# A change to a kernel

A Trainium2 kernel in raw Bass. Each change is traced through the code before it is run; then its result is given, and at the end why.

## The inputs

From the reference program:

~~~python
kernel_name = 'mk_gps_d1_gnn_r8_0906a6'
~~~

The reference program's inputs, by name, type and shape:

~~~text
x: float32 [12500, 256]
src: int32 [212500]
dst: int32 [212500]
L0_gnn_W1: float32 [256, 128]
L0_gnn_b1: float32 [128]
L0_gnn_W2: float32 [128, 256]
L0_gnn_b2: float32 [256]
L0_mix_W_qk: float32 [2, 256, 256]
L0_mix_b_qk: float32 [2, 256]
L0_mix_W_v: float32 [256, 256]
L0_mix_b_v: float32 [256]
L0_mix_gamma: float32 [256]
L0_mix_beta: float32 [256]
L0_ffn_attention_mask: float32 [8, 1, 1, 512]
L0_ffn_wr: float32 [256, 1]
L0_ffn_br: float32 [1]
L0_ffn_w1: float32 [256, 1024]
L0_ffn_b1: float32 [1024]
L0_ffn_w2: float32 [1024, 256]
L0_ffn_b2: float32 [256]
~~~

## The kernel

This version passes the check below. Parts that the changes do not touch are left out, as marked.

~~~python
import concourse.bass as bass
from concourse import mybir
from contextlib import ExitStack
import math
def gps_layer_kernel(nc, x, src, dst, W1, b1, W2, b2, W_qk, b_qk, W_v, b_v, gamma, beta, attention_mask, wr, br,
                     w1, fb1, w2, fb2, out):
    f32, bf16, i32, i16 = mybir.dt.float32, mybir.dt.bfloat16, mybir.dt.int32, mybir.dt.int16
    ALU, ACT, AX = mybir.AluOpType, mybir.ActivationFunctionType, mybir.AxisListType
    ds = bass.ds
    P = 128
    N, D = x.shape
    F = W1.shape[1]
    HID = w1.shape[1]
    E = src.shape[0]
    TILES = math.ceil(N / P)
    LAST = N - (TILES - 1) * P
    KD, KH = D // P, HID // P
    HALF = 8
    PAIR = 2 * HALF
    PAIRS = 4 * math.ceil(math.ceil(E / (PAIR * P)) / 4)
    SUB = 32
    SUBS = P // SUB
    WIN = 12
    UNIT = 2
    OH_BUFS = 4
# ... lines 26 to 31 stand in the diff
    EDGES_IN_LAST = E - (PAIRS - 1) * ROW
    PAD_NODE = TILES * P - 1
    GROUP = 14
    GROUPS = TILES // GROUP
    DEG_GROUPS = 4
# ... lines 37 to 47 stand in the diff
        def sb(name, shape, dt=f32):
            return ctx.enter_context(nc.sbuf_tensor(name, shape, dt))
        def sem(name):
            return ctx.enter_context(nc.semaphore(name))
        table = [nc.dram_tensor(f"table{i}", [TILES * P, F], f32).ap() for i in range(2)]
        base_rows = nc.dram_tensor("base_rows", [TILES * P, D], f32).ap()
        xs = sb("xs", [P, TILES, D])
        acc = sb("acc", [P, TILES + 1, F])
# ... lines 56 to 61 left out
        rstd = sb("rstd", [P, TILES])
        nmr = sb("nmr", [P, TILES])
        dinv = sb("dinv", [P, TILES])
        wts = sb("wts", [P, TILES])
        ctl = sb("ctl", [1, PAIRS + 1, 4], i32)
        gW1 = sb("gW1", [P, KD, F])
# ... lines 68 to 70 left out
        b1row = sb("b1row", [P, F])
# ... lines 72 to 76 left out
        epscol = sb("epscol", [P, 1])
# ... lines 78 to 82 left out
        def carve(*dims, dt=f32, start=None):
            if start is not None:
                at[0] = start
            n = math.prod(dims)
            words = n if dt not in (bf16, i16) else n // 2
            v = arena[:, at[0]:at[0] + words]
            at[0] += words
            assert at[0] <= ARENA, at[0]
            if dt != f32:
                v = v.bitcast(dt)
            names = " ".join("abcd"[:len(dims)])
            sizes = {"abcd"[i]: dims[i] for i in range(len(dims))}
            return v if len(dims) == 1 else v.rearrange(f"p ({names}) -> p {names}", **sizes)
        oh_r = carve(OH_BUFS, LANES, SUB * LANE, dt=bf16, start=0)
        oh_q = carve(OH_BUFS, LANES, WIN * LANE, dt=bf16)
        wide_r = carve(2, HALF, SUB, dt=bf16, start=0)
        wide_q = carve(2, HALF, SUBS * TILES, dt=bf16)
        r16 = carve(CHUNKS, dt=i16)
        q32 = carve(CHUNKS, dt=i16)
        r_of = carve(CHUNKS, dt=bf16)
        q_rel = carve(CHUNKS, dt=bf16)
        r_by_lane = carve(SUB * LANE, dt=bf16)
        q_by_lane = carve(WIN * LANE, dt=bf16)
        xTA = carve(XT_BUFS, D)
        zeros_b = carve(SUBS * TILES + WIN, dt=bf16)
# ... lines 108 to 115 stand in the diff
        ring = carve(2 * PAIR, F, start=0)
        S = carve(2, HALF, P)
        after_S = at[0]
        Wk = carve(KD, D)
        Wv = carve(KD, D)
        Wq = carve(KD, D)
        WqT = carve(KD, D)
        xn = carve(D)
# ... lines 124 to 133 left out
        xnD = gW1[:, :, :].rearrange("p k f -> p (k f)")
# ... lines 135 to 137 left out
        aggs = carve(F)
# ... lines 139 to 153 left out
        before = carve(TILES)
# ... lines 155 to 157 left out
        accf = acc[:, 0:TILES, :].rearrange("p t f -> p (t f)")
        src_rows_i = accf[:, 0:ROW].bitcast(i32)
        src_rows = accf[:, ROW:2 * ROW]
        dst_rows_i = accf[:, 2 * ROW:3 * ROW].bitcast(i32)
        dst_rows = accf[:, 3 * ROW:4 * ROW]
        HG = GROUP // 2
        STEPS = TILES // HG
        acc_slots = TILES * F // (HG * D)
# ... lines 166 to 171 left out
        rrow = accf[0:1, 4 * ROW:4 * ROW + 26 * PAIRS].rearrange("p (r n) -> p r n", r=13)
        low_row = rrow[:, 5, PAIRS:PAIRS + ALL_UNITS]
        low_of = carve(ALL_UNITS, start=ARENA - PAIRS)
        steps32 = carve(SUBS * TILES, start=ARENA - PAIRS - SUBS * TILES)
        stats = sb("stats", [P, 6])
        stats2 = sb("stats2", [P, 2, 6])
        mv = sb("mv", [P, 2])
        bank = [ctx.enter_context(nc.psum_tensor(f"bank{i}", [P, 512], f32)) for i in range(8)]
        visit_sum = [bank[0], bank[1]]
        pT, pK, pE, pG = bank[2], bank[3], bank[4], bank[5]
# ... lines 182 to 188 stand in the diff
        s_pad = sem("edge_padding_set")
        s_dst = sem("dst_rows_loaded")
        s_src = sem("src_rows_loaded")
        s_w1 = sem("W1_loaded")
        s_small = sem("small_inputs_loaded")
        s_const = sem("constants_made")
        s_masks = sem("partition_masks_made")
        s_rowsf = sem("dst_rows_as_float")
# ... lines 197 to 201 left out
        s_mvA = sem("x_stats_ready")
        s_sdA = sem("x_deviation_ready")
        s_mean = sem("W1_column_means_ready")
        s_w1c = sem("W1_centred")
        s_TA = sem("xn_transposed_first_pass")
        s_TAe = sem("xnT_evacuated_first_pass")
        s_hA = sem("h1_ready")
        s_hAe = sem("h1_evacuated")
        s_oh = sem("one_hots_ready")
        s_ohu = sem("one_hots_used")
        s_zero = sem("zeros_made")
        s_deg = sem("degrees_summed")
# ... lines 214 to 220 stand in the diff
        s_issue = sem("gathers_issued")
        s_dve = sem("vector_chain")
        s_bn = sem("x_stats_chain")
        s_passed = sem("waits_passed")
        s_gath = [[sem(f"gathered{h}_{k}") for k in range(HALF // 2)] for h in range(4)]
        s_S = [[sem(f"S_ready{i}_{h}") for h in range(2)] for i in range(2)]
        s_sum = [[sem(f"visit_summed{i}_{h}") for h in range(2)] for i in range(2)]
        s_fl = [[sem(f"visit_added{i}_{h}") for h in range(2)] for i in range(2)]
# ... lines 229 to 277 left out
        table_t = [t.rearrange("(t p) f -> p t f", p=P) for t in table]
# ... lines 279 to 281 left out
        def bc(ap, shape):
            return ap.broadcast_to(shape)
# ... lines 284 to 286 left out
        def control_words(engine_type, g, first, n):
            _, words = nc.values_load_multi_w_load_instructions(
                ctl[0:1, ds(g, 1), first:first + n].rearrange("p a c -> p (a c)"), engines=[engine_type], min_val=0,
# ... lines 290 to 299 left out
        def extra_steps(eng, engine_type, g, word):
            begin = nc.values_load(ctl[0:1, ds(g, 1), 3:4].rearrange("p a c -> p (a c)"), engines=[engine_type],
                                   min_val=0, max_val=2 * (TILES + 1) * PAIRS)
            begin = eng.snap(begin)
            windows = [within(eng, (word >> (8 * h)) & 0xFF, 1, TILES) for h in range(2)]
            return [(begin, windows[0]), (eng.snap(begin + windows[0] + 1), windows[1])]
        @block.sync
        def _(sp):
            sp.wait_ge(s_pad, 2)
            whole = (PAIRS - 1) // 16 * 16
            full = (PAIRS - 1) * ROW
            def load_edges(rows_i, e, landed):
                sp.dma_start(rows_i[0:whole, :], e[0:whole * ROW].rearrange("(p e) -> p e", e=ROW)).then_inc(landed, 16)
                sp.dma_start(rows_i[whole:PAIRS - 1, :],
                             e[whole * ROW:full].rearrange("(p e) -> p e", e=ROW)).then_inc(landed, 16)
                sp.dma_start(rows_i[PAIRS - 1:PAIRS, 0:EDGES_IN_LAST],
                             e[full:E].rearrange("(a e) -> a e", a=1)).then_inc(landed, 16)
            def load_x(g):
                tiles = slice(g * GROUP, min((g + 1) * GROUP, TILES - 1))
                sp.dma_start(xs[:, tiles, :], x_tiles[:, tiles, :]).then_inc(s_x[g], 16)
# ... lines 320 to 322 left out
            for g in range(1, GROUPS):
                load_x(g)
            sp.wait_ge(s_tail_zero, 1)
            sp.dma_start(xs[0:LAST, TILES - 1, :], x[(TILES - 1) * P:N, :]).then_inc(s_xtail, 16)
            sp.dma_start(gW2[:, :], W2).then_inc(s_small, 16)
            sp.dma_start(b1row[:, :], row(b1)).then_inc(s_small, 16)
            sp.dma_start(crow[:, :], row(b2)).then_inc(s_small, 16)
            sp.dma_start(wrrow[:, :], row(wr.rearrange("d o -> (d o)"))).then_inc(s_small, 16)
            sp.dma_start(fb2row[:, :], row(fb2)).then_inc(s_small, 16)
            sp.dma_start(brcol[:, :], row(br)).then_inc(s_small, 16)
            with nc.allow_non_contiguous_dma("per-partition biases"):
                sp.dma_start(fb1col[:, :], fb1.rearrange("(k p) -> p k", p=P)).then_inc(s_small, 16)
                sp.dma_start(sm[:, 8:10], gamma.rearrange("(k p) -> p k", p=P)).then_inc(s_small, 16)
# ... lines 336 to 344 stand in the diff
            sp.wait_ge(s_mixed, 1)
            sp.dma_start(fw1, w1.rearrange("(k p) h -> p k h", p=P)).then_inc(s_fw, 16)
            sp.dma_start(fw2, w2.rearrange("(k p) d -> p k d", p=P)).then_inc(s_fw, 16)
            sp.sem_inc(s_basew, 16)
            with sp.Fori(0, TILES) as t:
                sp.wait_ge(s_base, t + 1)
                sp.dma_start(base_t[:, ds(t, 1), :], base.rearrange("p (a d) -> p a d", a=1)).then_inc(s_basew, 16)
            sp.wait_ge(s_basew, 16 * (TILES + 1))
# ... lines 353 to 375 left out
        def _(pool):
            pool.memset(dst_rows_i[0:PAIRS, EDGES_IN_LAST:ROW], PAD_NODE).then_inc(s_pad, 1)
            pool.memset(src_rows_i[0:PAIRS, EDGES_IN_LAST:ROW], 0).then_inc(s_pad, 1)
            pool.memset(xs[:, TILES - 1, :], 0.0).then_inc(s_tail_zero, 1)
# ... lines 380 to 392 left out
            pool.iota(steps32, [[1, SUBS * TILES]], base=0, channel_multiplier=0,
                      allow_small_or_imprecise_dtypes=True).then_inc(s_const, 1)
            pool.iota(lanes32, [[1, SUB], [0, LANE]], base=0, channel_multiplier=0,
# ... lines 396 to 398 left out
            pool.tensor_scalar(q_by_lane, lanes32[:, 0:WIN * LANE], float(SUB), None, ALU.mult).then_inc(s_const, 1)
# ... lines 400 to 406 left out
            def gather_layer(layer):
                for gg in range(sets):
                    pool.wait_ge(s_idx, layer * sets + gg + 1)
                    for i in range(SETS):
# ... lines 411 to 413 left out
                            for k in range(HALF):
                                c = i * PAIR + h * HALF + k
                                pool.indirect_dma_start(
                                    ring[:, quarter * HALF + k, :], None, table[layer],
                                    bass.IndirectOffsetOnAxis(ap=idx_now[:, gg % 2, c:c + 1], axis=0),
                                ).then_inc(s_gath[quarter][k // 2], 16)
                        if i == 1 and gg + 1 < sets:
# ... lines 421 to 427 stand in the diff
            gather_layer(1)
        @block.scalar
        def _(act):
            act.dma_start(gW1[:, :, :], W1.rearrange("(k p) f -> p k f", p=P)).then_inc(s_w1, 16)
            for e in range(2):
                for b in range(PAIR // 4):
                    i = e * (PAIR // 4) + b
                    act.wait_ge(s_eT, i + 1)
                    view = bank[i % 2][:, 0:4 * PAIRS].rearrange("p (c g) -> p g c", g=PAIRS)
                    to = (dst_of if e == 0 else src_idx)[:, 0:CHUNKS].rearrange("p (g c) -> p g c", c=PAIR)
                    act.activation(to[:, :, 4 * b:4 * b + 4], view, ACT.Copy).then_inc(s_eTe, 1)
            def evacuate_x(n):
                act.wait_ge(s_TA, n + 1)
                if n >= XT_BUFS:
                    act.wait_ge(s_hA, n - XT_BUFS + 1)
# ... lines 443 to 466 stand in the diff
            act.dma_start(bvrow, row(b_v)).then_inc(s_mz, 16)
            def mix(t, n):
                act.wait_ge(s_mG, t + 1)
                act.activation(xn, xs[:, ds(t, 1), :].rearrange("p a d -> p (a d)"), ACT.Identity,
                               bias=nmr[:, ds(t, 1)], scale=rstd[:, ds(t, 1)]).then_inc(s_mxn, 1)
                act.wait_ge(s_mT, t + 1)
                act.activation(xT.rearrange("p k n -> p (k n)"), pT[:, 0:D], ACT.Copy).then_inc(s_mTe, 1)
                act.wait_ge(s_mb, t + 1)
                act.activation(sm[:, 22:24], sm[:, 20:22], ACT.Exp)
                for k in range(KD):
                    last = act.activation(ET[:, k, 0:n], pK[:, k * P:k * P + n], ACT.Exp, bias=sm[:, 24 + k:25 + k],
# ... lines 478 to 480 left out
                act.activation(En.rearrange("p k n -> p (k n)"), pE[:, 0:D], ACT.Copy).then_inc(s_mEe, 1)
            with act.Fori(0, TILES - 1) as t:
                mix(t, P)
            mix(TILES - 1, LAST)
            for i, (dsts, srcs) in enumerate(((GT, pT), (WqT, pK))):
                act.wait_ge(s_m1, i + 1)
                act.activation(dsts.rearrange("p k d -> p (k d)"), srcs[:, :], ACT.Copy).then_inc(s_m2, 1)
            act.wait_ge(s_m3, 2)
            act.activation(sm[:, 34:36], sm[:, 32:34], ACT.Sqrt, bias=epscol[:, 0:1]).then_inc(s_m2, 1)
            act.wait_ge(s_m1, 4)
            act.activation(Pmix[:, :, :].rearrange("p k d -> p (k d)"), pG[:, :], ACT.Copy).then_inc(s_m2, 1)
            act.wait_ge(s_mixed, 1)
            with act.Fori(0, TILES) as t:
                act.activation(xnD, xs[:, ds(t, 1), :].rearrange("p a d -> p (a d)"), ACT.Identity,
                               bias=nmr[:, ds(t, 1)], scale=rstd[:, ds(t, 1)]).then_inc(s_dxn, 1)
                act.wait_ge(s_dT, t + 1)
                act.activation(T3.rearrange("p k n -> p (k n)"), pT[:, 0:3 * P], ACT.Copy).then_inc(s_dTe, 1)
                act.wait_ge(s_var, t + 1)
                act.activation(sm[:, 40:41], mv[:, 1:2], ACT.Sqrt, bias=epscol[:, 0:1]).then_inc(s_sd, 1)
                act.wait_ge(s_lT, t + 1)
                act.activation(T3[:, 0:KD, :].rearrange("p k n -> p (k n)"), pT[:, 0:D], ACT.Copy).then_inc(s_lTe, 1)
                for half in range(2):
                    act.wait_ge(s_h, t * 2 + (half + 1))
                    for k in range(half * (KH // 2), (half + 1) * (KH // 2)):
                        last = act.activation(H[:, k, :], pH[half][:, (k % 4) * P:(k % 4 + 1) * P],
                                              ACT.Gelu_apprx_tanh, bias=fb1col[:, k:k + 1])
                    last.then_inc(s_H, 1)
        @block.tensor
        def _(pe):
            pe.wait_ge(s_const, 5)
            pe.wait_ge(s_w1, 16)
            for k in range(KD):
                last = nc.tensor.matmul(bank[4][:, 0:F], mean_of, gW1[:, k, :], start=(k == 0), stop=(k == KD - 1))
            last.then_inc(s_mean, 1)
            def transpose_edges(e):
                pe.wait_ge((s_rowsf, s_srcf)[e], 1)
                rows = (dst_rows, src_rows)[e]
                for b in range(PAIR // 4):
# ... lines 519 to 521 left out
                    for c in range(4):
                        k = 4 * b + c
                        last = nc.tensor.transpose(bank[i % 2][:, c * PAIRS:(c + 1) * PAIRS],
# ... lines 525 to 528 left out
            for i in range(4):
                last = nc.tensor.transpose(bank[6][0:1, i * P:i * P + PAIRS], rng[0:PAIRS, i:i + 1],
# ... lines 531 to 533 left out
            nc.tensor.matmul(bank[6][:, 0:ALL_UNITS], ones_row, low_row, start=True, stop=True)\
              .then_inc(s_low, 1)
            nc.tensor.matmul(bank[6][:, P:P + 2 * PAIRS], ones_row, rrow[:, 12, :], start=True, stop=True)\
# ... lines 537 to 540 left out
            def transposes_a(n):
                if n % GROUP == 0:
                    pe.wait_ge(s_x[n // GROUP], 16)
                if n == TILES - 1:
                    pe.wait_ge(s_xtail, 16)
                if n >= XT_BUFS:
                    pe.wait_ge(s_TAe, n - XT_BUFS + 1)
                for k in range(KD):
                    last = nc.tensor.transpose(bank[n % XT_BUFS][:, k * P:(k + 1) * P], xs[:, n, k * P:(k + 1) * P],
                                               ident[:, :])
# ... lines 551 to 560 stand in the diff
                first = g * UNITS // 2
                n = ((g + 1) * UNITS - 1) // 2 - first + 1
                _, words = nc.values_load_multi_w_load_instructions(
                    cols_row[0:1, first:first + n], engines=[mybir.EngineType.PE], min_val=0, max_val=(1 << 31) - 1)
                cols = []
                for w in words:
                    w = pe.snap(w)
                    for col in (w & 0xFFF, w >> 12):
                        cols.append(pe.snap(nc.s_assert_within(
                            pe.snap(col), 0, SUBS * TILES - 1,
                            skip_runtime_bounds_check_because="the kernel's own table of columns holds no other")))
                return cols[g * UNITS % 2:]
            def degrees_of_unit(u, col):
                pe.wait_ge(s_oh, u + 1)
                window = pDeg[0:SUB, ds(col, WIN)]
                for c in range(UNIT * PAIR):
                    r = oh_r[:, u % OH_BUFS, c // LANE, :].rearrange("p (n c) -> p n c", c=LANE)[:, :, c % LANE]
# ... lines 578 to 592 stand in the diff
                    for c in range(HALF):
                        last = nc.tensor.matmul(pDeg[0:SUB, 0:SUBS * TILES], wide_r[:, par, c, :], wide_q[:, par, c, :],
                                                start=(first and par == 0 and c == 0),
                                                stop=(last_gg and par == 1 and c == HALF - 1))
                    last.then_inc(s_ohu, 1)
            pe.wait_ge(s_win, 1)
# ... lines 599 to 618 stand in the diff
                        before[k]()
                    if k % 2 == 0:
                        pe.wait_ge(s_gath[quarter][k // 2], gg1)
                    last = nc.tensor.matmul(visit_sum[h][:, 0:F], S[:, h, k, :], ring[:, quarter * HALF + k, :],
                                            start=(k == 0), stop=(k == HALF - 1))
                return last
            def visit(layer, gg1, g1, quarter, before):
                h = quarter % 2
                pe.wait_ge(s_S[layer][h], g1)
                sum_half(h, quarter, gg1, before).then_inc(s_sum[layer][h], 1)
            def extra_visits(layer, gg1, g, par, word):
                with pe.If(word > 0):
                    for h, (begin, windows) in enumerate(extra_steps(pe, mybir.EngineType.PE, g, word)):
                        with pe.Fori(0, windows) as i:
                            pe.wait_ge(s_xS[layer], begin + i + 1)
                            sum_half(h, 2 * par + h, gg1, {}).then_inc(s_xsum[layer], 1)
                        pe.wait_ge(s_xS[layer], begin + windows + 1)
# ... lines 636 to 659 left out
            pe.wait_ge(s_ctl, 1)
# ... lines 661 to 677 left out
            with pe.Fori(0, TILES // 2) as gg:
# ... lines 679 to 708 left out
            with pe.Fori(TILES // 2 + 1, PAIRS // 2) as gg:
# ... lines 710 to 748 left out
            with pe.Fori(0, PAIRS // 2) as gg:
# ... lines 750 to 771 left out
            with pe.Fori(tend, TILES) as t:
# ... lines 773 to 779 left out
            for i in range(1 + len(ROUNDS)):
                pe.wait_ge(s_part, i + 1)
                nc.tensor.matmul(bank[2][:, 0:CAND], ones_m, part, start=True, stop=True).then_inc(s_cnt, 1)
            pe.wait_ge(s_part, 2 + len(ROUNDS))
            nc.tensor.matmul(bank[2][:, 0:TILES], ones_m, eq, start=True, stop=True)
            nc.tensor.matmul(bank[3][:, 0:TILES], lower, eq, start=True, stop=True)
            nc.tensor.matmul(bank[4][:, 0:1], ones_m, sm[:, 51:52], start=True, stop=True).then_inc(s_cnt, 1)
        @block.vector
        def _(dve):
            steps = [0]
            def link(ins):
                steps[0] += 1
                ins.then_inc(s_dve, 1)
                dve.wait_ge(s_dve, steps[0])
            dve.memset(epscol[:, :], EPS)
            dve.wait_ge(s_mean, 1)
            dve.tensor_tensor(gW1[:, :, :], gW1[:, :, :], bc(bank[4][:, 0:F].rearrange("p (a f) -> p a f", a=1), [P, KD, F]),
# ... lines 797 to 801 left out
            dve.tensor_reduce(rng[0:PAIRS, 0:2], halves, AX.X, ALU.min)
            dve.tensor_reduce(rng[0:PAIRS, 2:4], halves, AX.X, ALU.max).then_inc(s_rngdone, 1)
            dve.wait_ge(s_eTe, PAIR // 4)
            link(dve.tensor_scalar(r16, dst_of[:, :], SUB - 1, None, ALU.bitwise_and))
            dve.tensor_copy(r_of, r16)
            link(dve.tensor_tensor(q32, dst_of[:, :], r16, ALU.subtract))
            def stats_of_tile(n):
                if n % GROUP == 0:
# ... lines 810 to 816 stand in the diff
                dve.tensor_tensor(mean2, me, mo, ALU.add)
                dve.tensor_tensor(ssq, se, so, ALU.add)
                link(dve.tensor_tensor(dif, me, mo, ALU.subtract))
# ... lines 820 to 825 stand in the diff
            tiles_i = rrow[:, 10:12, :].bitcast(i32)
            span_i = cnt_r.bitcast(i32)
            m_r, done_r, one_r = rrow[:, 5, 0:PAIRS], rrow[:, 6, 0:PAIRS], rrow[:, 7, 0:PAIRS]
            rel_r = rrow[:, 8, 0:PAIRS + 2]
            flag_r = rrow[:, 9, 0:PAIRS + 2]
            low_i = rrow[:, 11, :].bitcast(i32).rearrange("p (g h) -> p g h", h=2)
            unit_r = rrow[:, 9, 0:2 * ALL_UNITS]
            unit_i = rrow[:, 8, 0:2 * ALL_UNITS].bitcast(i32)
            span_r = rrow[:, 7, PAIRS:PAIRS + ALL_UNITS]
            for h in range(2):
                dve.tensor_copy(lo_r.rearrange("p (g h) -> p g h", h=2)[:, :, h], bank[6][0:1, h * P:h * P + PAIRS])
                link(dve.tensor_copy(hi_r.rearrange("p (g h) -> p g h", h=2)[:, :, h],
                                     bank[6][0:1, (2 + h) * P:(2 + h) * P + PAIRS]))
# ... lines 839 to 841 left out
            dve.tensor_reduce(unit_r[:, 0:ALL_UNITS], lo_r.rearrange("p (u k) -> p u k", k=2 * UNIT), AX.X, ALU.min)
            link(dve.tensor_reduce(unit_r[:, ALL_UNITS:], hi_r.rearrange("p (u k) -> p u k", k=2 * UNIT), AX.X, ALU.max))
# ... lines 844 to 846 left out
            link(dve.tensor_scalar(low_row, unit_r[:, 0:ALL_UNITS], float(SUB), None, ALU.mult))
            link(dve.memset(zeros_b, 0.0))
            dve.sem_inc(s_zero, 1)
            low2 = unit_r[:, 0:ALL_UNITS].rearrange("p (w k) -> p w k", k=2)
            dve.scalar_tensor_tensor(cols_row, low2[:, :, 1], 4096.0, low2[:, :, 0], ALU.mult, ALU.add)
            link(dve.tensor_tensor(span_r, unit_r[:, ALL_UNITS:], unit_r[:, 0:ALL_UNITS], ALU.subtract))
# ... lines 853 to 857 left out
            dve.tensor_copy(base_col[:, :], bank[6][:, P:P + 2 * PAIRS])
            link(dve.tensor_copy(low_of, bank[6][:, 0:ALL_UNITS]))
            link(dve.tensor_tensor(q_rel.rearrange("p (u k) -> p u k", k=UNIT * PAIR),
                                   q32.rearrange("p (u k) -> p u k", k=UNIT * PAIR),
                                   bc(low_of.rearrange("p (u a) -> p u a", a=1), [P, ALL_UNITS, UNIT * PAIR]),
                                   ALU.subtract))
            def one_hots(kinds, cols, chunks):
                for to, of, width in kinds:
                    last = dve.tensor_tensor(
                        to, bc(steps32[:, 0:width].rearrange("p (a n) -> p a n", a=1), [P, chunks, width]),
                        bc(of[:, cols].rearrange("p (c a) -> p c a", a=1), [P, chunks, width]), ALU.is_equal)
                last.then_inc(s_oh, 1)
            def unit(u):
                if u >= OH_BUFS:
                    dve.wait_ge(s_ohu, u - OH_BUFS + 1)
                cols = slice(u * UNIT * PAIR, (u + 1) * UNIT * PAIR)
                for to, nodes, of, width in ((oh_r, r_by_lane, r_of, SUB), (oh_q, q_by_lane, q_rel, WIN)):
                    shape = [P, LANES, width, LANE]
                    last = dve.tensor_tensor(
                        to[:, u % OH_BUFS].rearrange("p l (n c) -> p l n c", c=LANE),
                        bc(nodes.rearrange("p (l n c) -> p l n c", l=1, c=LANE), shape),
                        bc(of[:, cols].rearrange("p (l n c) -> p l n c", n=1, c=LANE), shape), ALU.is_equal)
                last.then_inc(s_oh, 1)
            def in_full(gg, first):
                for par in range(2):
                    if not first:
                        dve.wait_ge(s_ohu, gg * 2 + par - 1)
                    one_hots(((wide_r[:, par], r16, SUB), (wide_q[:, par], q32, SUBS * TILES)),
                             ds(gg * PAIR + par * HALF, HALF), HALF)
            def control_table():
# ... lines 888 to 911 left out
                link(dve.scalar_tensor_tensor(tmp_r, flag_r, 128.0, rel_r, ALU.mult, ALU.add))
                link(dve.scalar_tensor_tensor(done_w, tmp_r[:, 0:PAIRS + 1], 256.0, tmp_r[:, 1:PAIRS + 2], ALU.mult,
# ... lines 914 to 926 left out
                link(dve.scalar_tensor_tensor(both_r, cnt2[:, :, 1], 256.0, cnt2[:, :, 0], ALU.mult, ALU.add))
                link(dve.tensor_tensor(both_r, both_r, some_r, ALU.mult))
                link(dve.tensor_copy(words(2, PAIRS), both_r))
                link(dve.tensor_tensor(steps_r, cnt2[:, :, 0], cnt2[:, :, 1], ALU.add))
                link(dve.scalar_tensor_tensor(steps_r, steps_r, 2.0, some_r, ALU.add, ALU.mult))
                link(dve.tensor_tensor_scan(sofar_r, steps_r, zero_r[:, 0:PAIRS], 0.0, ALU.add, ALU.add))
                link(dve.tensor_tensor(sofar_r, sofar_r, steps_r, ALU.subtract))
                dve.tensor_copy(words(3, PAIRS), sofar_r).then_inc(s_ctl, 1)
            span = dve.value_load(wide[0:1, 0:1], min_val=0, max_val=SUBS * TILES)
            links_before = steps[0]
# ... lines 937 to 984 stand in the diff
            def build(g, h, turn, base):
                return dve.scalar_tensor_tensor(
                    S[:, h], bc(dst_of[:, ds(g * PAIR + h * HALF, HALF)].rearrange("p (c a) -> p c a", a=1), [P, HALF, P]),
                    base, bc(ramp2[:, ds(turn, P)].rearrange("p (a n) -> p a n", a=1), [P, HALF, P]),
                    ALU.subtract, ALU.is_equal)
            def build_main(layer, g, h, turn):
                build(g, h, turn, base_col[:, ds(g * 2 + h, 1)]).then_inc(s_S[layer][h], 1)
            def add(h, t, turn):
                for k, mask in enumerate((from_base, below_base)):
                    a = acc[:, ds(t + k, 1), :].rearrange("p a f -> p (a f)")
                    last = dve.scalar_tensor_tensor(a, visit_sum[h][:, 0:F], mask[:, ds(turn, 1)], a, ALU.mult, ALU.add)
# ... lines 996 to 999 left out
            def extra_visits(layer, g, at_places, word):
                with dve.If(word > 0):
                    for h, (begin, windows) in enumerate(extra_steps(dve, mybir.EngineType.DVE, g, word)):
                        tile, turn = at_places[h]
                        base = sm[:, 61:62]
                        dve.tensor_copy(base, base_col[:, ds(g * 2 + h, 1)]).then_inc(s_xb[layer], 1)
                        dve.wait_ge(s_xb[layer], begin + 1)
                        dve.sem_inc(s_passed, 1)
                        with dve.Fori(0, windows) as i:
# ... lines 1009 to 1024 left out
            def finish_layer_1(t):
                a = acc[:, ds(t, 1), :].rearrange("p a f -> p (a f)")
                di = dinv[:, ds(t, 1)]
                dve.scalar_tensor_tensor(a, a, di, b1row[:, :], ALU.mult, ALU.add).then_inc(s_fin0, 1)
                dve.wait_ge(s_fin0, t + 1)
                dve.tensor_scalar(a, a, 0.0, di, ALU.max, ALU.mult).then_inc(s_fin, 1)
# ... lines 1031 to 1045 left out
            def mix_3(t):
                dve.wait_ge(s_mE, t + 1)
                dve.tensor_tensor(sm[:, 18:20], sm[:, 18:20], sm[:, 22:24], ALU.mult).then_inc(s_mch2, 1)
# ... lines 1049 to 1051 left out
                for k in range(KD):
                    last = dve.scalar_tensor_tensor(Gs[:, k, :], Gs[:, k, :], sm[:, 22 + k:23 + k],
                                                    pG[:, k * D:(k + 1) * D], ALU.mult, ALU.add)
# ... lines 1055 to 1077 left out
            with dve.Fori(1, TILES - 1) as g:
# ... lines 1079 to 1081 left out
            with dve.Fori(TILES - 1, TILES) as g:
# ... lines 1083 to 1085 left out
            link(dve.reciprocal(sm[:, 18:20], sm[:, 18:20]))
            for c in range(KD):
                last = dve.tensor_scalar(Gs[:, c, :], Gs[:, c, :], sm[:, 18 + c:19 + c], None, ALU.mult)
            last.then_inc(s_m3, 1)
            dve.tensor_copy(bqb, bc(sm[:, 12:14].rearrange("p (k a) -> p k a", a=1), [P, KD, P]))
            dve.wait_ge(s_m1, 3)
            link(dve.tensor_tensor(lam, pE[:, :].rearrange("p (c d) -> p c d", c=KD),
                                   bc(bvrow.rearrange("p (a d) -> p a d", a=1), [P, KD, D]), ALU.add))
            for c in range(KD):
                link(dve.bn_stats(stats2[:, c, :], lam[:, c, :]))
# ... lines 1096 to 1099 left out
            with dve.Fori(TILES, TILES + 1) as g:
                pair_of_layer_1(g, None, None)
            dve.wait_ge(s_m2, 3)
            link(dve.reciprocal(sm[:, 34:36], sm[:, 34:36]))
            link(dve.tensor_tensor(sm[:, 34:36], sm[:, 34:36], sm[:, 8:10], ALU.mult))
            link(dve.tensor_tensor(sm[:, 36:38], sm[:, 36:38], sm[:, 34:36], ALU.mult))
            link(dve.tensor_tensor(sm[:, 36:38], sm[:, 10:12], sm[:, 36:38], ALU.subtract))
            for c in range(KD):
                last = dve.tensor_scalar(lam[:, c, :], lam[:, c, :], sm[:, 34 + c:35 + c], sm[:, 36 + c:37 + c],
                                         ALU.mult, ALU.add)
            last.then_inc(s_m3, 1)
            with dve.Fori(TILES + 1, TILES + 2) as g:
# ... lines 1112 to 1115 left out
            with dve.Fori(TILES + 2, PAIRS - 1) as g:
# ... lines 1117 to 1122 left out
            with dve.Fori(tend, TILES) as t:
                finish_layer_1(t)
            dve.wait_ge(s_tab2, 16 * TILES)
            class Chain:
# ... lines 1127 to 1129 left out
                def step(self, t, ins):
                    self.k += 1
                    assert self.k <= Chain.PER
                    ins.then_inc(s_dch, 1)
                    dve.wait_ge(s_dch, t * Chain.PER + self.k)
            def ff_1(t, ch):
                ch.step(t, dve.tensor_scalar(aggs, acc[:, ds(t, 1), :].rearrange("p a f -> p (a f)"), dinv[:, ds(t, 1)],
                                             None, ALU.mult))
                dve.sem_inc(s_aggs, 1)
                ch.step(t, dve.tensor_tensor(x1, xs[:, ds(t, 1), :].rearrange("p a f -> p (a f)"), crow[:, :],
                                             ALU.add))
                dve.sem_inc(s_passed, 1)
            def ff_norm(t, ch):
                dve.wait_ge(s_y1, t + 1)
                ch.step(t, dve.tensor_tensor(x1, x1, pY1[:, 0:D], ALU.add))
                ch.step(t, dve.bn_stats(stats[:, :], x1))
# ... lines 1146 to 1148 left out
                ch.step(t, dve.reciprocal(sm[:, 41:42], sm[:, 40:41]))
                dve.tensor_scalar(ln, x1, mv[:, 0:1], sm[:, 41:42], ALU.subtract, ALU.mult).then_inc(s_ln, 1)
            def ff_route(t, ch):
# ... lines 1152 to 1155 left out
                ch.step(t, dve.tensor_tensor_reduce(out=x1, in0=ln, in1=wrrow[:, :], scale=1.0, scalar=0.0,
                                                    op0=ALU.mult, op1=ALU.add, accum_out=sm[:, 42:43]))
                ch.step(t, dve.tensor_tensor(sm[:, 43:44], sm[:, 42:43], brcol[:, :], ALU.add))
                dve.tensor_copy(wts[:, ds(t, 1)], sm[:, 43:44])
                assert ch.k == Chain.PER
            def ff_3(t):
                rows = xs[:, ds(t, 1), :].rearrange("p a f -> p (a f)")
# ... lines 1163 to 1165 left out
                dve.tensor_scalar(rows, rows, sm[:, 43:44], None, ALU.mult).then_inc(s_wd, 1)
# ... lines 1167 to 1193 left out
            with dve.Fori(1, PAIRS - 1) as g:
# ... lines 1195 to 1201 left out
            def prepare_selection():
# ... lines 1203 to 1208 left out
                link(dve.tensor_tensor_scan(lower, ident[:, :], bc(zer[:, 0:1], [P, P]), 0.0, ALU.add, ALU.add))
                link(dve.tensor_tensor(lower, lower, ident[:, :], ALU.subtract))
                link(dve.tensor_scalar(sm[:, 57:58], lower[:, LAST:LAST + 1], 1.0, 3.0e38, ALU.subtract, ALU.mult))
# ... lines 1212 to 1221 left out
            with dve.If(tend + 1 < TILES):
                with dve.Fori(tend + 1, TILES) as t:
# ... lines 1224 to 1228 left out
            link(dve.tensor_tensor(wts[:, TILES - 1:TILES], wts[:, TILES - 1:TILES], lower[:, LAST:LAST + 1], ALU.mult))
            link(dve.tensor_tensor(wts[:, TILES - 1:TILES], wts[:, TILES - 1:TILES], sm[:, 57:58], ALU.add))
            link(dve.memset(key_i, 0))
            link(dve.tensor_scalar(eq, wts[:, :], 0.0, 0.0, ALU.is_ge, ALU.add, accum_out=part[:, 0:1]))
            dve.sem_inc(s_part, 1)
            dve.wait_ge(s_cnt, 1)
            link(dve.tensor_scalar(sm[:, 55:56], bank[2][:, 0:1], float(KSEL), None, ALU.is_ge))
            link(dve.tensor_scalar(sm[:, 58:59], sm[:, 55:56], 2.0, -1.0, ALU.mult, ALU.add))
            link(dve.tensor_scalar(sm[:, 56:57], sm[:, 55:56], float(KSEL - (N - KSEL + 1)), float(N - KSEL + 1),
                                   ALU.mult, ALU.add))
            link(dve.tensor_scalar(ws, wts[:, :], sm[:, 58:59], None, ALU.mult))
            link(dve.tensor_tensor(ws[:, TILES - 1:TILES], ws[:, TILES - 1:TILES], lower[:, LAST:LAST + 1], ALU.mult))
            link(dve.tensor_tensor(ws[:, TILES - 1:TILES], ws[:, TILES - 1:TILES], sm[:, 57:58], ALU.add))
            for i, (b, n) in enumerate(ROUNDS):
                m = (1 << n) - 1
                link(dve.tensor_tensor(cand_i[:, 0:m], steps_of[:, i, 0:m].bitcast(i32), bc(key_i, [P, m]),
# ... lines 1245 to 1250 left out
                link(dve.tensor_scalar(cand[:, 0:m], bank[2][:, 0:m], sm[:, 56:57], 0.0, ALU.is_ge, ALU.add,
                                       accum_out=rb))
                link(dve.tensor_scalar(add_i, rb, float(1 << b), None, ALU.mult))
                link(dve.tensor_tensor(key_i, key_i, add_i, ALU.bitwise_or))
            link(dve.tensor_scalar(key, key, sm[:, 58:59], None, ALU.mult))
            thr = key
            link(dve.tensor_scalar(gt, wts[:, :], thr, 0.0, ALU.is_gt, ALU.add, accum_out=sm[:, 51:52]))
            link(dve.memset(colsum, 0.0))
            link(dve.tensor_scalar(eq, wts[:, :], thr, None, ALU.is_equal))
            dve.sem_inc(s_part, 1)
            dve.wait_ge(s_cnt, 2 + len(ROUNDS))
            link(dve.tensor_copy(colsum, bank[2][:, 0:TILES]))
            link(dve.tensor_tensor_scan(before, colsum, zer, 0.0, ALU.add, ALU.add))
            link(dve.tensor_tensor(before, before, colsum, ALU.subtract))
            link(dve.tensor_tensor(before, before, bank[3][:, 0:TILES], ALU.add))
            link(dve.tensor_scalar(sm[:, 59:60], bank[4][:, 0:1], -1.0, float(KSEL), ALU.mult, ALU.add))
            link(dve.scalar_tensor_tensor(selw, before, sm[:, 59:60], eq, ALU.is_lt, ALU.mult))
            link(dve.tensor_tensor(selw, selw, gt, ALU.add))
            for i in range(STEPS):
                dve.wait_ge(s_tl[i % SLOTS], 16 * (i // SLOTS + 1))
                for j in range(HG):
                    t = i * HG + j
                    last = dve.scalar_tensor_tensor(slots[i % SLOTS][:, j, :], xs[:, t, :], selw[:, t:t + 1],
                                                    slots[i % SLOTS][:, j, :], ALU.mult, ALU.add)
# ... lines 1275 to 1297 left out
~~~

## The check

Each version is built for the chip and then run in the instruction-level simulator with its race detector on. The run must end, and the outputs must be finite and agree with the reference within bounds. A version can fail by a data race, a semaphore race, a deadlock, NaN or inf, wrong values, a read of memory that it has not written, or a refusal by the build. The simulator fills memory that was never written with NaN and refuses most reads of bytes that still belong to an earlier tile.

## Change 1, to the kernel above

~~~diff
--- before.py
+++ after.py
@@ -26,6 +26,7 @@
     LANE = 2
     XT_BUFS = 4
     LEAD = 2
+    H1_SLOTS = 8
     SETS = 4
     ROW = PAIR * P
     CHUNKS = PAIRS * PAIR
@@ -37,11 +38,14 @@
     UNITS = PAIRS // UNIT // DEG_GROUPS
     ALL_UNITS = PAIRS // UNIT
     LANES = UNIT * PAIR // LANE
+    TABLE1_PARTS = [(g * GROUP, (g + 1) * GROUP) for g in range(GROUPS - 1)]
+    TABLE1_PARTS += [(TILES - GROUP, TILES - GROUP // 2), (TILES - GROUP // 2, TILES)]
+    CTL_TILE = 4 * ROW // F
     KSEL = max(1, int(0.5 * N)) - 1
     EPS = 1e-5
     assert D == KD * P and F == P and HID == KH * P and GROUPS * GROUP == TILES and PAIRS <= P
     assert DEG_GROUPS * UNITS * UNIT == PAIRS and 1 < DEG_GROUPS < GROUPS - 2
-    assert LEAD < GROUP - 1 and UNITS <= GROUP and ALL_UNITS % 2 == 0 and ALL_UNITS < TILES and SUB >= WIN
+    assert LEAD < XT_BUFS and 4 * ROW + 26 * PAIRS <= F * TILES and UNITS <= GROUP and ALL_UNITS % 2 == 0 and UNITS + GROUP <= ALL_UNITS and SUB >= WIN
     assert 0 < EDGES_IN_LAST <= ROW and PAD_NODE >= N
     ctx = ExitStack()
     with ctx:
@@ -108,8 +112,8 @@
         cols_row = carve(ALL_UNITS // 2)[0:1, :].bitcast(i32)
         ones_row = carve(P)[0:1, :]
         mean_of = carve(P)
-        statsA = carve(TILES, 6)
-        mean2, ssq, dif = carve(TILES), carve(TILES), carve(TILES)
+        statsA = carve(GROUP, 6)
+        mean2, ssq, dif = carve(GROUP), carve(GROUP), carve(GROUP)
         iota_n = carve(P)
         lanes32 = carve(SUB * LANE)
         assert at[0] <= ARENA - PAIRS - SUBS * TILES
@@ -182,7 +186,10 @@
         pY1, pY = bank[3], bank[4]
         pH = [bank[5], bank[6]]
         pDeg = bank[7]
+        both = wts
         ramp2 = bank[7][:, 0:2 * P]
+        def h1_slot(n):
+            return bank[4 + n % H1_SLOTS // 4][:, n % 4 * F:(n % 4 + 1) * F]
         s_tail_zero = sem("x_tail_zeroed")
         s_xtail = sem("x_tail_loaded")
         s_x = [sem(f"x_group_loaded{g}") for g in range(GROUPS)]
@@ -214,7 +221,7 @@
         s_low = sem("first_columns_broadcast")
         s_win = sem("windows_ready")
         s_sq = sem("sqrt_degrees_ready")
-        s_scaled = sem("table1_tiles_ready")
+        s_both = sem("x_scales_ready")
         s_tab1 = sem("table1_written")
         s_ctl = sem("control_table_ready")
         s_idx = sem("indices_ready")
@@ -336,9 +343,9 @@
                 sp.dma_start(sm[:, 10:12], beta.rearrange("(k p) -> p k", p=P)).then_inc(s_small, 16)
                 sp.dma_start(sm[:, 12:14], b_qk[0, :].rearrange("(k p) -> p k", p=P)).then_inc(s_small, 16)
                 sp.dma_start(sm[:, 14:16], b_qk[1, :].rearrange("(k p) -> p k", p=P)).then_inc(s_small, 16)
-            with sp.Fori(0, GROUPS) as g:
-                sp.wait_ge(s_scaled, g + 1)
-                sp.dma_start(table_t[0][:, ds(g * GROUP, GROUP), :], acc[:, ds(g * GROUP, GROUP), :]).then_inc(s_tab1, 16)
+            for first, past in TABLE1_PARTS:
+                sp.wait_ge(s_hAe, past)
+                sp.dma_start(table_t[0][:, first:past, :], acc[:, first:past, :]).then_inc(s_tab1, 16)
             with sp.Fori(0, TILES) as t:
                 sp.wait_ge(s_fin, t + 1)
                 sp.dma_start(table_t[1][:, ds(t, 1), :], acc[:, ds(t, 1), :]).then_inc(s_tab2, 16)
@@ -421,7 +428,7 @@
                             next_indices(gg + 1)
             pool.wait_ge(s_eTe, 2 * (PAIR // 4))
             next_indices(0)
-            pool.wait_ge(s_tab1, 16 * GROUPS)
+            pool.wait_ge(s_tab1, 16 * len(TABLE1_PARTS))
             gather_layer(0)
             next_indices(0)
             pool.wait_ge(s_tab2, 16 * TILES)
@@ -443,24 +450,30 @@
                 act.activation(xTA[:, n % XT_BUFS, :], bank[n % XT_BUFS][:, 0:D], ACT.Copy).then_inc(s_TAe, 1)
             def evacuate_h1(n):
                 act.wait_ge(s_hA, n + 1)
-                act.activation(acc[:, n, :], bank[4 + n % 2][:, 0:F], ACT.Copy).then_inc(s_hAe, 1)
-            def deviations():
-                act.wait_ge(s_mvA, 1)
-                act.activation(rstd[:, :], ssq, ACT.Sqrt, bias=epscol[:, 0:1], scale=1.0 / D).then_inc(s_sdA, 1)
-                act.wait_ge(s_deg, 1)
-                for j in range(SUBS):
-                    last = act.activation(dinv[j * SUB:(j + 1) * SUB, :], pDeg[0:SUB, j:SUBS * TILES:SUBS], ACT.Sqrt,
-                                          bias=1.0)
-                last.then_inc(s_sq, 1)
-            for n in range(TILES + LEAD):
-                if n == DEG_GROUPS * GROUP:
-                    deviations()
+                if n % GROUP == 0:
+                    act.wait_ge(s_both, n // GROUP + 1)
+                if n == CTL_TILE:
+                    act.wait_ge(s_ctl, 1)
+                act.activation(acc[:, n, :], h1_slot(n), ACT.Copy, scale=both[:, n:n + 1]).then_inc(s_hAe, 1)
+            def deviations(g):
+                act.wait_ge(s_mvA, g + 1)
+                act.activation(rstd[:, g * GROUP:(g + 1) * GROUP], ssq, ACT.Sqrt, bias=epscol[:, 0:1],
+                               scale=1.0 / D).then_inc(s_sdA, 1)
+            deviations(0)
+            act.wait_ge(s_deg, 1)
+            for j in range(SUBS):
+                last = act.activation(dinv[j * SUB:(j + 1) * SUB, :], pDeg[0:SUB, j:SUBS * TILES:SUBS], ACT.Sqrt, bias=1.0)
+            last.then_inc(s_sq, 1)
+            behind = H1_SLOTS - 2
+            for n in range(TILES + behind):
                 if n < TILES:
                     evacuate_x(n)
-                if n >= LEAD:
-                    evacuate_h1(n - LEAD)
+                if n >= behind:
+                    evacuate_h1(n - behind)
+                    if (n - behind) % GROUP == GROUP // 3 and (n - behind) // GROUP + 1 < GROUPS:
+                        deviations((n - behind) // GROUP + 1)
             act.wait_ge(s_small, 16 * 11)
-            act.wait_ge(s_tab1, 16 * GROUPS)
+            act.wait_ge(s_tab1, 16 * len(TABLE1_PARTS))
             act.dma_start(Wk, W_qk[1].rearrange("(k p) e -> p k e", p=P)).then_inc(s_mz, 16)
             act.dma_start(Wq, W_qk[0].rearrange("(k p) e -> p k e", p=P)).then_inc(s_mz, 16)
             act.dma_start(Wv, W_v.rearrange("(k p) e -> p k e", p=P)).then_inc(s_mz, 16)
@@ -551,10 +564,10 @@
                 last.then_inc(s_TA, 1)
             def h1_a(n):
                 pe.wait_ge(s_TAe, n + 1)
-                if n >= 2:
-                    pe.wait_ge(s_hAe, n - 1)
+                if n >= H1_SLOTS:
+                    pe.wait_ge(s_hAe, n - H1_SLOTS + 1)
                 for k in range(KD):
-                    last = nc.tensor.matmul(bank[4 + n % 2][:, 0:F], xTA[:, n % XT_BUFS, k * P:(k + 1) * P], gW1[:, k, :],
+                    last = nc.tensor.matmul(h1_slot(n), xTA[:, n % XT_BUFS, k * P:(k + 1) * P], gW1[:, k, :],
                                             start=(k == 0), stop=(k == KD - 1))
                 last.then_inc(s_hA, 1)
             def first_columns(g):
@@ -578,15 +591,6 @@
                     q = oh_q[:, u % OH_BUFS, c // LANE, :].rearrange("p (n c) -> p n c", c=LANE)[:, :, c % LANE]
                     last = nc.tensor.matmul(window, r, q, start=False, stop=False)
                 last.then_inc(s_ohu, 1)
-            def h1_tiles(first, past, windows):
-                for n in range(first, past):
-                    if windows and n % GROUP == 0:
-                        cols = first_columns(n // GROUP)
-                    transposes_a(n)
-                    if n >= LEAD:
-                        h1_a(n - LEAD)
-                    if windows and n % GROUP < UNITS:
-                        degrees_of_unit(n // GROUP * UNITS + n % GROUP, cols[n % GROUP])
             def degrees_in_full(gg, first, last_gg):
                 for par in range(2):
                     pe.wait_ge(s_oh, gg * 2 + par + 1)
@@ -599,20 +603,24 @@
             span = pe.value_load(wide[0:1, 0:1], min_val=0, max_val=SUBS * TILES)
             with pe.If(span < WIN):
                 nc.tensor.matmul(pDeg[0:SUB, 0:SUBS * TILES + WIN], zeros_b[:, 0:SUB], zeros_b, start=True, stop=False)
-                h1_tiles(0, DEG_GROUPS * GROUP, True)
+                for g in range(DEG_GROUPS):
+                    cols = first_columns(g)
+                    for i in range(UNITS):
+                        degrees_of_unit(g * UNITS + i, cols[i])
                 nc.tensor.matmul(pDeg[0:SUB, 0:SUBS * TILES + WIN], zeros_b[:, 0:SUB], zeros_b, start=False,
                                  stop=True).then_inc(s_deg, 1)
             with pe.Else():
-                h1_tiles(0, DEG_GROUPS * GROUP, False)
                 degrees_in_full(0, True, False)
                 with pe.Fori(1, PAIRS - 1) as gg:
                     degrees_in_full(gg, False, False)
                 degrees_in_full(PAIRS - 1, False, True)
                 pe.wait_ge(s_ohu, 2 * PAIRS)
                 pe.sem_inc(s_deg, 1)
-            h1_tiles(DEG_GROUPS * GROUP, TILES, False)
-            for n in range(TILES - LEAD, TILES):
-                h1_a(n)
+            for n in range(TILES + LEAD):
+                if n < TILES:
+                    transposes_a(n)
+                if n >= LEAD:
+                    h1_a(n - LEAD)
             def sum_half(h, quarter, gg1, before):
                 for k in range(HALF):
                     if k in before:
@@ -810,7 +818,7 @@
                     dve.wait_ge(s_x[n // GROUP], 16)
                 if n == TILES - 1:
                     dve.wait_ge(s_xtail, 16)
-                return dve.bn_stats(statsA[:, n, :], xs[:, n, :])
+                return dve.bn_stats(statsA[:, n % GROUP, :], xs[:, n, :])
             def sums_of_stats(last):
                 link(last)
                 me, se, mo, so = (statsA[:, :, i] for i in (1, 2, 4, 5))
@@ -820,6 +828,12 @@
                 link(dve.scalar_tensor_tensor(dif, dif, float(D) / 4, dif, ALU.mult, ALU.mult))
                 link(dve.tensor_tensor(ssq, ssq, dif, ALU.add))
                 dve.sem_inc(s_mvA, 1)
+            def scales_of_group(g):
+                gs = slice(g * GROUP, (g + 1) * GROUP)
+                dve.wait_ge(s_sdA, g + 1)
+                link(dve.reciprocal(rstd[:, gs], rstd[:, gs]))
+                dve.scalar_tensor_tensor(nmr[:, gs], mean2, -0.5, rstd[:, gs], ALU.mult, ALU.mult)
+                dve.tensor_tensor(both[:, gs], rstd[:, gs], dinv[:, gs], ALU.mult).then_inc(s_both, 1)
             dve.wait_ge(s_rngT, 1)
             lo_r, hi_r, cnt_r, zero_r, vin_r = (rrow[:, i, :] for i in range(5))
             tile_lo_r, tile_hi_r = rrow[:, 10, :], rrow[:, 11, :]
@@ -937,48 +951,37 @@
             with dve.If(span < WIN):
                 for u in range(ALL_UNITS):
                     unit(u)
-                    stats_of_tile(u)
-                    if u == UNITS:
-                        control_table()
-                for n in range(ALL_UNITS, TILES):
-                    last = stats_of_tile(n)
-                sums_of_stats(last)
+                    if UNITS <= u < UNITS + GROUP:
+                        stats_of_tile(u - UNITS)
             with dve.Else():
                 steps[0] = links_before
-                control_table()
-                for n in range(TILES):
-                    last = stats_of_tile(n)
-                sums_of_stats(last)
                 dve.tensor_scalar(q32, q32, 1.0 / SUB, None, ALU.mult).then_inc(s_bn, 1)
                 dve.wait_ge(s_bn, 1)
                 in_full(0, True)
                 with dve.Fori(1, PAIRS) as gg:
                     in_full(gg, False)
-            dve.wait_ge(s_sdA, 1)
-            link(dve.reciprocal(rstd[:, :], rstd[:, :]))
-            dve.scalar_tensor_tensor(nmr[:, :], mean2, -0.5, rstd[:, :], ALU.mult, ALU.mult)
+                for n in range(GROUP):
+                    stats_of_tile(n)
+            sums_of_stats(dve.memset(acc[:, TILES, :], 0.0))
             dve.wait_ge(s_sq, 1)
             link(dve.reciprocal(dinv[:, :], dinv[:, :]))
-            both = wts
-            link(dve.tensor_tensor(both[:, :], rstd[:, :], dinv[:, :], ALU.mult))
-            def scale(g):
-                gs = slice(g * GROUP, (g + 1) * GROUP)
-                dve.wait_ge(s_hAe, (g + 1) * GROUP)
-                dve.tensor_tensor(acc[:, gs, :], acc[:, gs, :],
-                                  bc(both[:, gs].rearrange("p (t a) -> p t a", a=1), [P, GROUP, F]),
-                                  ALU.mult).then_inc(s_scaled, 1)
+            scales_of_group(0)
+            for g in range(1, GROUPS):
+                for n in range(g * GROUP, (g + 1) * GROUP):
+                    last = stats_of_tile(n)
+                sums_of_stats(last)
+                if g == 3:
+                    control_table()
+                scales_of_group(g)
             dve.wait_ge(s_masks, 2)
-            dve.memset(acc[:, TILES, :], 0.0)
             dve.tensor_scalar(ramp2[:, 0:P - 1], iota_n[:, 1:P], float(P - 1), None, ALU.add)
             link(dve.tensor_scalar(ramp2[:, P - 1:2 * P - 1], iota_n, float(P - 1), None, ALU.add))
-            for g in range(GROUPS):
-                scale(g)
             dve.wait_ge(s_eTe, 8)
             dve.memset(sm[:, 16:18], -3.0e38)
             dve.memset(sm[:, 18:20], 0.0)
             link(dve.memset(Gs, 0.0))
             dve.wait_ge(s_small, 16 * 11)
-            dve.wait_ge(s_tab1, 16 * GROUPS)
+            dve.wait_ge(s_tab1, 16 * len(TABLE1_PARTS))
             for layer in range(2):
                 for h in range(2):
                     dve.sem_inc(s_sum[layer][h], 2)
~~~

### Trace

1. Hunks in order.
 - `H1_SLOTS = 8` is new.
 - `TABLE1_PARTS` and `CTL_TILE` are new, and the asserts change.
 - `statsA`, `mean2`, `ssq` and `dif` shrink from TILES to GROUP columns, so `iota_n` and `lanes32` move down in the arena.
 - `both = wts` moves up. `h1_slot(n)` puts eight 128-column slots in banks 4 and 5.
 - `s_scaled` becomes `s_both`.
 - SP writes table 0 by `TABLE1_PARTS` on `s_hAe`. Pool, ACT and DVE wait for `16 * len(TABLE1_PARTS)`.
 - ACT: `evacuate_h1` scales by `both`, `deviations(g)` is per group, and h1 runs 6 tiles behind.
 - PE: `h1_a` uses the slots. Degrees run first, then all h1 tiles.
 - DVE: statistics and scales are per group, `control_table` runs at `g == 3`, and `scale(g)` is gone.

2. Constants. ROW = 16*128 = 2048, so `CTL_TILE` = 8192/128 = 64. `rrow` starts at column 8192 of `accf`, which is tile 64. The assert `4 * ROW + 26 * PAIRS <= F * TILES` keeps it inside the tiles. `PAIRS - 1` as a loop end after `TILES + 2` implies PAIRS > TILES. UNITS + GROUP <= ALL_UNITS lets all 14 group-0 statistics fit in the unit loop.

3. Table parts. There are GROUPS-1 full groups plus two halves of 7, all disjoint and covering TILES. Each is one DMA with 16 increments, and every waiter uses the same length. SP waits `s_hAe >= past`, raised by the ACT evacuations themselves, which run in FIFO order. This closes.

4. Does the start deadlock? DVE runs the units, needing `s_ohu` from PE. PE runs the degrees, needing `s_oh`. Neither needs ACT here. DVE then raises `s_mvA` to 1. ACT does `deviations(0)`, waits `s_deg`, and raises `s_sq`. DVE inverts `dinv` and raises `s_both` to 1. ACT's tile loop starts only after `s_sq`, and its first h1 evacuation (n=6) waits `s_both >= 1`. There is no cycle.

5. Does the pipeline deadlock? PE does T(n), then h1(n-2). ACT does x(n), then h1e(n-6).
 - T(n) needs x(n-4).
 - x(n) needs T(n) and h1(n-4), both earlier on PE.
 - h1(m) for m>=8 needs `s_hAe >= m-7`, so h1(8) needs h1e(0), which sits in ACT trip 6.
 - h1(50) needs h1e(42), in ACT trip 48, before x(50).
 - The last, h1(TILES-1), needs h1e(TILES-9), which precedes the end of ACT's loop.
 No cycle.

6. Group handshakes. ACT runs `deviations(1)` after h1e(4), and h1e(14) waits `s_both >= 2`. DVE raises `s_mvA` to 2 before waiting `s_sdA >= 2`. Group 4 (tiles 56 to 69) contains tile 64, where ACT waits `s_ctl`. `control_table()` at g==3 comes before `scales_of_group(3)`, hence before group 4. This closes. The last deviation is GROUPS-1, bounded by `< GROUPS`.

7. Reuse of the small statistics. `ssq` of group g is read by ACT and signalled through `s_sdA`. DVE waits on that in `scales_of_group(g)` before the next `sums_of_stats`, so it is not overwritten early. `mean2` is read on DVE only, and a linked `bn_stats` comes between. `rstd` is linked before `nmr` and `both` read it. For group 0, `link` sits on the `memset` after the statistics. DVE is strict FIFO, and the memset follows them.

8. Do the If and Else link counts agree? No `link` remains in either branch: `unit`, `stats_of_tile` and `in_full` carry none, and the Else uses `s_bn`. Both leave `links_before`, so later `s_dve` waits match.

9. Who writes `both` before ACT reads it? `dve.tensor_tensor(both[:, gs], ...).then_inc(s_both, 1)` does, and ACT waits at each group's first tile. The scale is a [128,1] fp32 operand, which ACTIVATE takes. The Trainium skill mentions special operand handling for Copy but no refusal of a pointer scale. Arithmetic: (x·W1 centred)·rstd·dinv equals the former product.

10. `iota_n` is now lower, and the `ramp2` reads come after the final `s_both`, no longer before something `s_tab1` depends on. Can a weight DMA overwrite it? With TILES=98 and PAIRS=104 the printed carves place `iota_n` near 8398. `Wk`, `Wv` and `Wq` end at 7680. `WqT` is written by ACT only after later PE or DVE signals; `xn` ends at 8448, past the start of `iota_n`. `bvrow` is placed in left-out lines, so this suspicion stays open and unproved.

11. The slots. `bank[4 + n % H1_SLOTS // 4][:, n % 4 * F:...]` gives tiles 0-3 in bank 4, 4-7 in bank 5, and 8 in bank 4 again. A group's `start` clears the bank's bits but not its data. The other slots hold finished groups, so their values stand.

12. Can PE write a bank while ACT reads it? Trip n=8 on ACT: `evacuate_x(8)` raises `s_TAe` to 9, then `evacuate_h1(2)` reads bank 4, columns 256:384. It waits `s_hA >= 3`, long met. On PE, `h1_a(8)` writes bank 4, columns 0:128, on all partitions. Its waits are `s_TAe >= 9`, just met, and `s_hAe >= 1`, met at trip 6. Nothing orders h1e(2) against h1(8); both are released by the same increment. Unread slots 1 to 3 of bank 4 may all be in evacuation while slot 0 is rewritten.

13. Is that a steady pattern? For n=9, ACT reads tile 3 in bank 4 and PE writes tile 9 in bank 4. For n=12, ACT reads tile 6 in bank 5 and PE writes tile 12 in bank 5. For n=10, ACT reads tile 4 (bank 5) and PE writes bank 4. So about half the trips pair the two engines in one bank. The earlier form used `bank[4 + n % 2]` with one tile per bank and `s_hAe >= n-1`, which kept them apart. The Trainium skill (PSUM page) says a TensorE write with a ScalarE read on one bank and quadrant collides even at disjoint columns, and that guards must be by bank, not address.

14. Other banks. Transposes use banks 0-3, one tile each, with `s_TAe` guarding reuse. ACT's read of `pDeg` in bank 7 follows `s_deg`. DVE writes `ramp2` in bank 7 after `s_sq`. These close.

15. Weighing. The waits, counts and values hold. The firm fault is the unordered sharing of banks 4 and 5 between PE writes and ACT reads, first possible at tile 8. Byte ranges are disjoint, so a detector working only on addresses would miss it, but the check counts bank conflicts as races. The `iota_n` overlay is second and unproved. The forecast is a PSUM bank conflict in the h1 slots.

Verdict before the run: it fails with a data race (chance of passing: 37 in 100).

### Result

The version failed with a data race.

~~~text
PsumBankConflict: PSUM bank conflict (core 0): PE WRITE(bank4) and the earlier Activation READ(bank4) both use PSUM bank 4, partitions 0-31, and nothing orders them: the earlier instruction is Activation instruction #26 and engine PE is only synchronized with Activation instructions through #25.
Prior Instruction I-10780 : ACT Activation wait:S[h1_ready]>=3 out=[dt.float32@acc_set+256:[[12672, 128], [1, 128]]] in=[dt.float32@bank4_set+256:[[512, 128], [1, 128]], 0, dt.float32@wts_set+2:[[98, 128], [1, 1]], 0] func=ActivationFunctionType.Copy  update:S[h1_evacuated]++1
Current Instruction I-13838 :  PE Matmult wait:S[h1_evacuated]>=1 out=[dt.float32@bank4_set:[[512, 128], [1, 128]]] in=[dt.float32@gW1_set:[[256, 128], [1, 128]], dt.float32@arena_set+6764:[[12160, 128], [1, 128]]] start_tensor_calc=True stop_tensor_calc=False tile_size=(128, 128) tile_position=(0, 0) 
~~~

## Trying a fix

Steps 12 and 13 found it: Activation #26, released by h1_ready>=3, reads bank4 at +256, while the PE Matmult released by h1_evacuated>=1 writes bank4 at +0. Both waits must count whole four-tile banks. The `ramp2` writes of step 10 also need to precede the last `s_both`.

~~~diff
--- before.py
+++ after.py
@@ -450,5 +450,5 @@
                 act.activation(xTA[:, n % XT_BUFS, :], bank[n % XT_BUFS][:, 0:D], ACT.Copy).then_inc(s_TAe, 1)
             def evacuate_h1(n):
-                act.wait_ge(s_hA, n + 1)
+                act.wait_ge(s_hA, min(TILES, n // 4 * 4 + 4))
                 if n % GROUP == 0:
                     act.wait_ge(s_both, n // GROUP + 1)
@@ -566,5 +566,5 @@
                 pe.wait_ge(s_TAe, n + 1)
                 if n >= H1_SLOTS:
-                    pe.wait_ge(s_hAe, n - H1_SLOTS + 1)
+                    pe.wait_ge(s_hAe, n // 4 * 4 - H1_SLOTS + 4)
                 for k in range(KD):
                     last = nc.tensor.matmul(h1_slot(n), xTA[:, n % XT_BUFS, k * P:(k + 1) * P], gW1[:, k, :],
@@ -973,8 +973,9 @@
                 if g == 3:
                     control_table()
+                if g == GROUPS - 1:
+                    dve.wait_ge(s_masks, 2)
+                    dve.tensor_scalar(ramp2[:, 0:P - 1], iota_n[:, 1:P], float(P - 1), None, ALU.add)
+                    link(dve.tensor_scalar(ramp2[:, P - 1:2 * P - 1], iota_n, float(P - 1), None, ALU.add))
                 scales_of_group(g)
-            dve.wait_ge(s_masks, 2)
-            dve.tensor_scalar(ramp2[:, 0:P - 1], iota_n[:, 1:P], float(P - 1), None, ALU.add)
-            link(dve.tensor_scalar(ramp2[:, P - 1:2 * P - 1], iota_n, float(P - 1), None, ALU.add))
             dve.wait_ge(s_eTe, 8)
             dve.memset(sm[:, 16:18], -3.0e38)
~~~

ACT reads a bank only after all its tiles are written, and PE rewrites it only after all are evacuated. h1(8) needs h1e(3), in ACT trip 9, whose T(9) precedes h1(8) on PE; h1e(0) needs h1(3), released by x(3). The minimum with TILES covers the partial last bank. No cycle shows. Moving `ramp2` leaves the link count alone and orders `iota_n` before `s_tab1`. The left-out carves and later bank users remain the risk. Chance of passing: 77 in 100.

The patched version passed the check.

The run reports no bank conflict on the paths that it took; the patched version was not run on a chip. The patch cures the fault and gives up `h1_a(8)` starting after tile 0's evacuation: it now waits for tile 3's. One tile per bank in `h1_slot`, with two slots, would also keep the two engines apart, but it was not run and would take back the deeper pipeline. No run tested alone the hunk for the `ramp2` writes that "need to precede the last `s_both`".

## Why change 1 failed

The deciding rule, stated by the message and the Trainium skill's PSUM page, is that two engines must be ordered by bank and quadrant, not by address. Before the change each bank held one tile, so the wait for that tile's evacuation covered the whole bank. A chip would be harmed too when the accesses overlap: the PSUM page gives a collision error and wrong read data, even at disjoint columns.

The trace in hindsight. The trace's forecast was right. Step 12 decided it, naming the very pair, tile 2's read against tile 8's write.

Step 12 is false in "Unread slots 1 to 3 of bank 4 may all be in evacuation": tile 1 is evacuated in trip 7, before `evacuate_x(8)`, so only slots 2 and 3 remain. Its "both are released by the same increment" is also false: tile 2's read waits for `s_hA` >= 3 and merely follows `evacuate_x(8)` on ACT.

Step 10 took 98 and 104 for the sizes. The message's 98-column `wts` and offset 6764 bear them out, and `iota_n` does start at 8398. No run settled its doubt. The patched version moves the `ramp2` reads ahead of the last group's `s_both`, so they precede `s_tab1`.

To carry over. When several PSUM tiles are packed into one bank to deepen a pipeline, check that each write is ordered against every other engine's reads in the same bank and 32-partition quadrant, not only those of the reused columns, and that each read is ordered against the producer's other writes there.
